# A change to a kernel

A Trainium2 kernel in raw Bass for eight cores. Each change is traced through the code before it is run; then its result is given, and at the end why.

## The inputs

From the reference program:

~~~python
kernel_name = 'mk_hybrid_d1_jaxref_r8_d144c7'
~~~

The reference program's inputs, by name, type and shape, before any split over the cores:

~~~text
L0_attn_a_x: float32 [4, 1024, 128]
L0_attn_a_ln1_w: float32 [128]
L0_attn_a_ln1_b: float32 [128]
L0_attn_a_ln2_w: float32 [128]
L0_attn_a_ln2_b: float32 [128]
L0_attn_a_time_decay: float32 [128]
L0_attn_a_time_first: float32 [128]
L0_attn_a_tmk: float32 [128]
L0_attn_a_tmv: float32 [128]
L0_attn_a_tmr: float32 [128]
L0_attn_a_att_kw: float32 [128, 128]
L0_attn_a_att_vw: float32 [128, 128]
L0_attn_a_att_rw: float32 [128, 128]
L0_attn_a_att_ow: float32 [128, 128]
L0_attn_a_f_tmk: float32 [128]
L0_attn_a_f_tmr: float32 [128]
L0_attn_a_f_kw: float32 [512, 128]
L0_attn_a_f_rw: float32 [128, 128]
L0_attn_a_f_vw: float32 [128, 512]
L0_attn_b_Wq: float32 [128, 128]
L0_attn_b_bq: float32 [128]
L0_attn_b_Wk: float32 [128, 128]
L0_attn_b_bk: float32 [128]
L0_attn_b_Wv: float32 [128, 128]
L0_attn_b_bv: float32 [128]
L0_attn_b_Wo: float32 [128, 128]
L0_attn_b_bo: float32 [128]
L0_attn_b_gamma: float32 [128]
L0_attn_b_beta: float32 [128]
L0_attn_b_rel_bias: float32 [16, 32, 32]
L0_ffn_gate: float32 [128, 8]
L0_ffn_W1: float32 [8, 128, 256]
L0_ffn_b1: float32 [8, 256]
L0_ffn_W2: float32 [8, 256, 128]
L0_ffn_b2: float32 [8, 128]
~~~

## The kernel

This version passes the check below. Parts that the changes do not touch are left out, as marked.

~~~python
from contextlib import ExitStack
from dataclasses import dataclass
import itertools
import numpy as np
import concourse.bass as bass
from concourse import mybir
F32 = mybir.dt.float32
BF16 = mybir.dt.bfloat16
F32R = mybir.dt.float32r
ALU = mybir.AluOpType
ACT = mybir.ActivationFunctionType
AX = mybir.AxisListType
P = 128
CORES = 8
B, T, C = 4, 1024, 128
PER_BATCH = CORES // B
NOWN = T // PER_BATCH
SLOTS = NOWN // P
TC = 256
NT = T // TC
CH = 512
NB = T // P
FB = 4
E, HB = 8, 2
NH, D = 16, 8
HG = 4
S = 32
SW = 20
EPS = 1e-5
NEG = -1.0e30
TERMS = 6
QK_ROWS = TERMS * D
REL0 = QK_ROWS
MASK0 = REL0 + 3 * SW
MAX0 = MASK0 + 2
MAX_PARTS = 2
ROWS = MAX0 + MAX_PARTS
KEY_ROWS = 64
VW = D + 1
# ... lines 40 to 44 left out
HALVES = 2
HQ, HS = NOWN // HALVES, SLOTS // HALVES
GROUPS = [(half, g) for half in range(HALVES) for g in range(HG)]
def banks_for_maxima(half):
    first = [[(j, slot, 0, CH, 0, False)] for j in range(HG) for slot in range(HS)] if half else []
# ... lines 50 to 52 left out
def packs_of_scores(half):
    pairs = [[[[(j, kb + i, 0, HQ, i * HQ) for i in range(2)] for j in (j0, j0 + 1)] for j0 in range(0, HG, 2)]
             for kb in range(0, 4 * half + 2, 2)]
    last = [[[(j, 4 * half + 2 + i, P, P, (j % 2) * HQ + i * P) for j in (j0, j0 + 1) for i in range(2)]
# ... lines 57 to 62 left out
PACKED = {
    "first": [("centre", P), ("mean", P), ("vecs", 22)],
# ... lines 65 to 68 left out
    "rel": [("rel", NH * S), ("grid_own", NOWN)],
# ... lines 70 to 72 left out
(LN1W, LN1B, LN2W, LN2B, DECAY, FIRST, TMK, TMV, TMR, FTMK, FTMR, GAM, BET, BO, BQ, BK,
 BV, C_EPS, C_EPS2, C_ONE) = range(20)
def build(nc, x, w, out):
    with ExitStack() as ctx:
        def sb(name, shape, dt=F32):
            return ctx.enter_context(nc.sbuf_tensor(name, shape, dt))
# ... lines 79 to 83 left out
        with ExitStack() as room:
            def product(name, shape):
                return room.enter_context(nc.sbuf_tensor(name, shape, F32R))
            HG_HI, HG_LO = (product(name, [P, NHG, HB, CH]) for name in ("gated_hi", "gated_lo"))
# ... lines 88 to 96 left out
        X = sb("X", [P, T])
        XP = sb("XP", [P, T])
        H = sb("H", [P, T + 1])
        cst, at_col = {}, {}
        for group, fields in PACKED.items():
            if group == "rel":
# ... lines 103 to 120 left out
        WIDE_BUFS = [(RS[1][:].rearrange("p a n -> p (a n)"), *(t[:].rearrange("p a n -> p (a n)").unsqueeze(1)
# ... lines 122 to 127 left out
        HGT, R = [work[:, i] for i in (0, 1)], [work[:, i] for i in (2, 3)]
        OWN_HGT, OWN_R = ([work[:, j, i, :].rearrange("p (k n) -> p k n", k=HB) for i in range(2)] for j in (2, 3))
        QL = sb("QL", [P, HG, HG, NOWN], BF16)
        QU = sb("QU", [P, HG, HG, HQ], BF16)
        KK = sb("KK", [P, HG, HG, T], BF16)
        VS = sb("VS", [P, HG, VG + 32])
        def words(ap):
            return ap.bitcast(F32) if ap.dtype != F32 else ap
        space = [[under_gated[:, :], GATED_WORDS, 0],
                 [work[:].rearrange("p a b c -> p (a b c)"), 4 * HB * CH, 0],
                 [words(KK[:].rearrange("p a b c -> p (a b c)")), HG * HG * T // 2, 0],
                 [words(QU[:].rearrange("p a b c -> p (a b c)")), HG * HG * NOWN // 4, 0],
                 [words(QL[:].rearrange("p a b c -> p (a b c)")), HG * HG * NOWN // 2, 0],
                 [VS[:].rearrange("p a b -> p (a b)"), HG * (VG + 32), 0]]
        def cut(where, n):
            ap, size, used = space[where]
            assert used + n <= size, (where, used, n, size)
            space[where][2] += n
            return ap[:, used:used + n]
        GATED, WORK, IN_KK, IN_QU, IN_QL, IN_VS = range(6)
        w1_raw = cut(IN_QL, E * HB * P).rearrange("p (e n) -> p e n", e=E)
        w2_raw = cut(IN_QL, E * HB * P).rearrange("p (e k n) -> p e k n", e=E, k=HB)
        REL_WORDS = 3 * NOWN // 2
        REL3 = [under_own[:, g * REL_WORDS:(g + 1) * REL_WORDS].bitcast(BF16).rearrange("p (a n) -> p a n", a=3)
                for g in range(HG)]
        c_rel = cut(IN_QU, NH * S + NOWN)
        rel, grid = c_rel[:, 0:NH * S], c_rel[:, NH * S:]
        RF = [cut(IN_QU, NOWN), cut(IN_QU, NOWN), rel, grid]
        H2 = cut(IN_VS, T + 1)
        LN2_BUFS = (under_h[:, T // 2:T // 2 + TC], under_h[:, T + T // 2:T + T // 2 + TC].unsqueeze(1),
                    under_h[:, T + T // 2 + TC:2 * T].unsqueeze(1), under_h[:, T // 2 + TC:T])
        block = ctx.enter_context(nc.Block())
        def vec(i):
            return at_col["vecs"][:, i:i + 1]
        def tile(t, c, first=0):
            return t[:, first + c * TC:first + (c + 1) * TC]
# ... lines 164 to 169 left out
        def load_packed(e, g):
            rows = S if g == "rel" else P
            dst = c_rel[0:S] if g == "rel" else cst[g][:, :]
            e.dma_start(dst, w[g][0:rows]).then_inc(s_c[g], 16)
        class Norm:
            def __init__(self, tag, n, src, dst, src_ready, banks, twice=False, affine=None, keep=None,
# ... lines 176 to 180 left out
                self.n, self.src, self.dst, self.src_ready, self.banks = n, src, dst, src_ready, banks
# ... lines 182 to 197 left out
            def pe_centre(self, e, c):
# ... lines 199 to 204 left out
                if self.own_first:
                    ps, blocks = (t.rearrange("p (a two n) -> p a two n", two=2, n=P) for t in (self.cent_ps(c), self.src(c)))
                    for side in range(2):
                        for k, part in enumerate(("centre_even", "centre_odd")):
                            m = e.matmul(ps[:, :, side, :], at_col[part], blocks[:, :, (side + k) % 2, :], start=(k == 0),
# ... lines 210 to 223 left out
            def act_scale(self, e, c):
# ... lines 225 to 229 left out
                if self.twice:
                    ins = e.activation(logs[:, 0, :], self.var_ps(c), ACT.Ln, scale=1.0 + EPS, bias=vec(C_EPS2))
                else:
                    ins = e.activation(logs[:, 0, :], self.var_ps(c), ACT.Ln, bias=vec(C_EPS))
                if self.keep:
                    ins = e.activation(logs[:, 1, :], self.var_ps(c), ACT.Ln, bias=vec(C_EPS))
# ... lines 236 to 238 left out
            def dve(self, e, c):
                e.wait_ge(self.scaled, self.base + c + 1)
                dst = self.dst(c)
                _, _, factors, plain = self.bufs[c % self.nb]
                if self.affine:
                    dst = plain
# ... lines 245 to 250 left out
            def act_affine(self, e, c):
                e.wait_ge(self.normed, self.base + c + 1)
                e.activation(self.dst(c), self.bufs[c % self.nb][3], ACT.Identity, scale=vec(self.affine[0]),
                             bias=vec(self.affine[1])).then_inc(self.affined, 1)
# ... lines 255 to 270 left out
        class TimeMix:
# ... lines 272 to 280 left out
            WM = cut(IN_KK, 6 * P).rearrange("p (m h n) -> p m h n", m=3, h=2)
# ... lines 282 to 297 left out
            def dve_prepare(self, e):
# ... lines 299 to 301 left out
                e.wait_ge(s_c["first"], 16)
# ... lines 303 to 307 left out
                for m in range(3):
                    e.tensor_scalar(self.WM[:, m, 0, :], kvr[:, m, :], vec(TMK + m), None, ALU.mult)
                    last = e.tensor_scalar(self.WM[:, m, 1, :], kvr[:, m, :], mix1[:, m:m + 1], None, ALU.mult)
                last.then_inc(self.weights, 1)
            def act_prepare(self, e):
                e.activation(small[:, 7:8], vec(DECAY), ACT.Exp).then_inc(self.decay, 1)
                e.wait_ge(self.decay, 1)
                e.activation(negw, small[:, 7:8], ACT.Copy, scale=-1.0).then_inc(self.decay, 1)
            def pe_kvr(self, e, c):
# ... lines 317 to 326 left out
                for m, ps in enumerate((self.k(c), self.v(c), self.r_ps)):
                    for half, src in enumerate((self.hi(H, c), self.lo(H, c))):
                        last = e.matmul(ps, self.WM[:, m, half, :], src, start=(half == 0), stop=(half == 1),
                                        skip_group_check=True)
                last.then_inc(self.kvr, 1)
# ... lines 332 to 340 left out
            def dve_exponents(self, e, c):
# ... lines 342 to 347 left out
                e.tensor_tensor_scan(self.hi(self.PPC, c), negw.to_broadcast([P, TC]), self.k(c),
                                     self.PPC[:, c * TC:c * TC + 1], ALU.add, ALU.max).then_inc(self.max, 1)
# ... lines 350 to 352 left out
                e.scalar_tensor_tensor(out=self.PM[c % 2], in0=self.k(c), scalar=u, in1=self.lo(self.PPC, c),
                                       op0=ALU.add, op1=ALU.max).then_inc(self.pm, 1)
# ... lines 355 to 358 left out
                e.scalar_tensor_tensor(out=ea[:, 3, :], in0=self.k(c), scalar=u, in1=self.PM[c % 2],
                                       op0=ALU.add, op1=ALU.subtract).then_inc(self.expo, 1)
            def pool_exponent(self, e, c):
                e.wait_ge(self.pm, c + 1)
                e.tensor_tensor(self.EA[c % 2][:, 2, :], self.lo(self.PPC, c), self.PM[c % 2],
                                ALU.subtract).then_inc(self.expo_pool, 1)
# ... lines 365 to 368 left out
            def dve_scans(self, e, c):
                ex = self.EA[c % 2]
                e.wait_ge(self.exped, c + 1)
                e.tensor_tensor(self.EV[c % 2], ex[:, 1, :], self.v(c), ALU.mult).then_inc(self.ev, 1)
                if c:
                    e.wait_ge(self.bb, c)
                e.tensor_tensor_scan(self.hi(self.BBC, c), ex[:, 0, :], ex[:, 1, :], self.BBC[:, c * TC:c * TC + 1],
                                     ALU.mult, ALU.add).then_inc(self.bb, 1)
# ... lines 377 to 379 left out
                e.tensor_tensor_scan(self.hi(self.AAC, c), ex[:, 0, :], self.EV[c % 2], self.AAC[:, c * TC:c * TC + 1],
                                     ALU.mult, ALU.add).then_inc(self.aa, 1)
                e.tensor_tensor(self.NV[c % 2], ex[:, 3, :], self.v(c), ALU.mult).then_inc(self.nv, 1)
            def pool_sums(self, e, c):
# ... lines 384 to 387 left out
                e.tensor_tensor(self.G3[c % 2], ex[:, 2, :], self.lo(self.BBC, c), ALU.mult).then_inc(self.den0, 1)
                e.wait_ge(self.den0, c + 1)
                e.tensor_tensor(self.G3[c % 2], self.G3[c % 2], ex[:, 3, :], ALU.add).then_inc(self.den, 1)
                e.wait_ge(self.aa, c + 1)
                e.tensor_tensor(self.G1[c % 2], ex[:, 2, :], self.lo(self.AAC, c), ALU.mult).then_inc(self.g, 1)
            def dve_den(self, e, c):
                e.wait_ge(self.sig, c + 1)
                e.wait_ge(self.den, c + 1)
                e.scalar_tensor_tensor(out=self.G3[c % 2], in0=self.SG[c % 2][:, 0, :], scalar=1.0, in1=self.G3[c % 2],
                                       op0=ALU.add, op1=ALU.mult).then_inc(self.num, 1)
                e.wait_ge(self.g, c + 1)
                e.wait_ge(self.nv, c + 1)
                e.tensor_tensor(self.NV[c % 2], self.NV[c % 2], self.G1[c % 2], ALU.add).then_inc(self.num, 1)
                e.wait_ge(self.num, 2 * c + 2)
                e.tensor_tensor(self.NV[c % 2], self.NV[c % 2], self.SG[c % 2][:, 1, :], ALU.mult).then_inc(self.numa, 1)
# ... lines 403 to 409 left out
            def dve_rw(self, e, c):
                e.wait_ge(self.inv, c + 1)
                e.wait_ge(self.numa, c + 1)
                e.tensor_tensor(self.G1[c % 2], self.NV[c % 2], self.RC[c % 2], ALU.mult).then_inc(self.rw, 1)
# ... lines 414 to 420 left out
            def dve_add(self, e, c):
                e.wait_ge(self.out, c + 1)
                e.tensor_tensor(tile(XP, c), self.o_ps, tile(XP, c), ALU.add).then_inc(self.added, 1)
        class ChannelMix:
# ... lines 425 to 437 left out
            def dve_prepare(self, e, _):
                e.wait_ge(s_c["cm"], 16)
                e.tensor_scalar(self.WR[:, 0, :], at_col["f_rw"], vec(FTMR), None, ALU.mult)
                e.tensor_scalar(self.WR[:, 1, :], at_col["f_rw"], mix1[:, 4:5], None, ALU.mult).then_inc(self.weights, 1)
            def dve_mix(self, e, c):
# ... lines 443 to 445 left out
                e.tensor_scalar(self.TK[c % 2], tile(H2, c), mix1[:, 3:4], None, ALU.mult).then_inc(self.tk, 1)
                e.wait_ge(self.tk, c + 1)
                e.scalar_tensor_tensor(out=self.XK[c % 2], in0=tile(H2, c, 1), scalar=vec(FTMK), in1=self.TK[c % 2],
                                       op0=ALU.mult, op1=ALU.add).then_inc(self.xk, 1)
            def pe_r(self, e, c):
                ln2.wait_done(e, c + 1)
                if c == 0:
                    e.wait_ge(self.weights, 1)
                    e.wait_ge(rel_read, HG)
# ... lines 455 to 475 left out
            def act_sigmoid(self, e, c):
# ... lines 477 to 485 left out
                e.activation(self.LG[c % 2], sg[:, 0, :], ACT.Ln, bias=vec(C_ONE)).then_inc(self.logged, 1)
                e.wait_ge(self.logged, c + 1)
                e.activation(self.LG[c % 2], self.LG[c % 2], ACT.Exp, scale=-1.0).then_inc(self.inv, 1)
            def dve_square(self, e, c):
                r = self.RL[c % 2][:, 0:2, :]
                e.wait_ge(self.relu, c + 1)
                e.tensor_tensor(r, r, r, ALU.mult).then_inc(self.sq_dve, 1)
            def pool_square(self, e, c):
                r = self.RL[c % 2][:, 2:4, :]
                e.wait_ge(self.relu, c + 1)
                e.tensor_tensor(r, r, r, ALU.mult).then_inc(self.sq_pool, 1)
            def pool_residual(self, e, c):
                e.wait_ge(tm.added, c + 1)
                e.tensor_tensor(tile(X, c), tile(X, c), tile(XP, c), ALU.add).then_inc(self.xs, 1)
# ... lines 500 to 511 left out
            def pool_sigmoid(self, e, c):
                t = self.SG[c % 2][:, 1, :]
                e.wait_ge(self.inv, c + 1)
                e.tensor_tensor(t, t, self.LG[c % 2], ALU.mult).then_inc(self.gate, 1)
            def dve_finish(self, e, c):
# ... lines 517 to 519 left out
                e.tensor_tensor(kv, self.o_ps, sigmoid, ALU.mult).then_inc(self.kv, 1)
                e.wait_ge(self.kv, c + 1)
                e.wait_ge(self.xs, c + 1)
                e.tensor_tensor(tile(X, c), kv, tile(X, c), ALU.add).then_inc(self.xa, 1)
# ... lines 524 to 533 left out
        class Experts:
# ... lines 535 to 568 left out
            def pe_logits(self, e, c):
# ... lines 570 to 573 left out
                if self is f1 and c == 2:
                    e.wait_ge(self.turned_s, self.q0 + 1)
# ... lines 576 to 583 left out
            def dve_gates(self, e, i):
# ... lines 585 to 589 left out
                AT, GATED = (gate_small[:, i:i + 2, 0:nb * E].rearrange("p k (b e) -> p k b e", e=E)
                             for i in (5, 7))
                top, first, diff, ratio, both = (gate_m[:, i, 0:nb] for i in (0, 1, 2, 3, 4))
# ... lines 593 to 617 left out
                elif part == 2:
                    e.wait_ge(self.expd, self.q0 + q + 1)
# ... lines 620 to 640 left out
            def pe_turn(self, e, q):
                e.wait_ge(self.parts, self.q0 + q + 1)
# ... lines 643 to 648 left out
            def dve_turned(self, e, q):
                e.wait_ge(self.turned, self.q0 + q + 1)
                e.tensor_copy(self.gates(q), self.turn_ps[q][:, 0:self.width]).then_inc(self.turned_s, 1)
            def pe_z(self, e, s):
# ... lines 653 to 662 left out
                ps = self.z_ps[s % 2]
# ... lines 664 to 669 left out
            def pe_spread(self, e, s):
                q, ex = divmod(s, E)
                e.wait_ge(self.turned_s, self.q0 + q + 1)
# ... lines 673 to 676 left out
            def act_relu(self, e, s):
# ... lines 678 to 681 left out
                for k in range(HB):
                    ins = e.activation(self.room.r[s % 2][:, k, :], self.z_ps[s % 2][:, k, :], ACT.Relu,
                                       bias=at_col["b1"][:, ex * HB + k:ex * HB + k + 1])
                ins.then_inc(self.relu, 1)
            def dve_gate(self, e, s):
# ... lines 687 to 691 left out
                e.tensor_tensor(self.room.gated[s % 2], self.room.r[s % 2],
                                self.g_ps.unsqueeze(1).to_broadcast([P, HB, self.width]), ALU.mult).then_inc(self.gated, 1)
# ... lines 694 to 703 left out
            def hid_lo_part(self, e, s, made):
                e.wait_ge(self.hid_hi, self.s0 + s + 1)
                e.tensor_tensor(self.room.lo[:, s % NHG], self.room.gated[s % 2], self.room.hi[:, s % NHG].bitcast(F32),
                                ALU.subtract).then_inc(made, 1)
# ... lines 708 to 713 left out
            def pe_y_hi(self, e, s):
# ... lines 715 to 720 left out
                if self is f1 and s < E and ex % HALF == 0:
# ... lines 722 to 733 left out
            def dve_add(self, e, q):
                xc = self.x[:, q * self.width:(q + 1) * self.width]
                e.wait_ge(self.y, self.s0 + (q + 1) * E)
                e.tensor_tensor(xc, self.y_ps(q), xc, ALU.add).then_inc(self.added, 1)
# ... lines 738 to 745 left out
        def dve_weights_lo(e, i):
            raw, hi, lo = weight_parts[i]
            e.wait_ge(w_hi, i + 1)
            e.tensor_tensor(lo, raw, hi.bitcast(F32), ALU.subtract).then_inc((w1_split, w2_split)[i // 2], 1)
        def dve_b2(e, _):
# ... lines 751 to 758 left out
            for k in range(2):
                step(e.scalar_tensor_tensor(out=b2t[:, :], in0=b2p[:, :], scalar=at_col["b2_at"][:, k:k + 1],
                                            in1=(full, b2t[:, :])[k], op0=ALU.mult, op1=ALU.add))
                step(e.tensor_copy(b2p[:, :], b2t[:, :]))
        rel_mm, rel_read = sem("rel_product"), sem("rel_copied")
        rel_chain, rel_done = sem("rel_chain"), sem("rel_parts")
        rel_bank = (6, 7, 5, 6)
        def pe_rel(e, g):
            if g == 0:
                e.wait_ge(s_c["rel"], 16)
            if g == 3:
                e.wait_ge(rel_read, 1)
            e.matmul(bank[rel_bank[g]], rel[0:S, g * P:(g + 1) * P], grid[0:S, :], start=True, stop=True).then_inc(rel_mm, 1)
        def act_rel(e, g):
            e.wait_ge(rel_mm, g + 1 if g < 2 else HG)
            e.activation(RF[g], bank[rel_bank[g]], ACT.Copy, scale=GRID_SCALE).then_inc(rel_read, 1)
        def pool_rel(e, n):
            g, i = divmod(n, 4)
            f, p3 = RF[g], REL3[g]
            if n == 0:
                e.wait_ge(f1.parts, 2)
            if i == 0:
                e.wait_ge(rel_read, g + 1)
                e.tensor_scalar(p3[:, 0, :], f, 1.0, 1.0, ALU.mult, ALU.mult).then_inc(rel_chain, 1)
                return
            e.wait_ge(rel_chain, 3 * g + i)
            if i == 1:
                e.tensor_tensor(f, f, p3[:, 0, :], ALU.subtract).then_inc(rel_chain, 1)
            elif i == 2:
                e.tensor_scalar(p3[:, 1, :], f, 1.0, 1.0, ALU.mult, ALU.mult).then_inc(rel_chain, 1)
            else:
                e.tensor_tensor(p3[:, 2, :], f, p3[:, 1, :], ALU.subtract).then_inc(rel_done, 1)
# ... lines 791 to 799 left out
        NM = [cut_work(HS * HG).rearrange("p (s j) -> p s j", s=HS) for _ in range(2)]
        NU = [cut_work(HS * HG).rearrange("p (s j) -> p s j", s=HS) for _ in range(2)]
        NMAX = MAX_PARTS * HG
        N3 = [cut_work(HS * NMAX // 2, BF16).rearrange("p (s r) -> p s r", s=HS) for _ in range(2)]
        MXT = [cut_work(HQ // 2, BF16) for _ in range(2)]
        RCP = [cut_work(HS * HG).rearrange("p (s j) -> p s j", s=HS) for _ in range(2)]
        in_h = [[under_h[:, T * i + q * CH:T * i + (q + 1) * CH] for i in range(2)] for q in range(HALVES)]
        K3 = [[a[:, 0:CH // 2].bitcast(BF16), a[:, CH // 2:].bitcast(BF16), b[:, 0:CH // 2].bitcast(BF16)] for a, b in in_h]
        ATT = [b[:, CH // 2:].rearrange("p (s c) -> p s c", s=HS) for _, b in in_h]
        Q3 = [cst[g][:, 0:3 * HQ // 2].bitcast(BF16).rearrange("p (a n) -> p a n", a=3) for g in ("tm", "cm")]
        XO, HO = XP[:, 0:NOWN], XP[:, NOWN:T]
        KF = XP[:, 0:CH]
        QF = [HO[:, (1 - h) * HQ:(2 - h) * HQ] for h in range(HALVES)]
        OS = [X[:, i * CH:i * CH + HQ] for i in range(2)]
        ATTT = H[:, 0:NOWN]
        a_names = ("own_x", "k_mm", "k_hi", "k_split", "q_mm", "q_f32", "q_split", "vs", "prep", "v_mm", "q0_ld", "q_ld", "q1_ld", "q2_ld",
                   "k_ld", "u_ld", "rel_ld", "u_rel_ld", "key_rows", "mask_rows", "ready", "free", "n3", "n3c", "mxt", "scores", "exps", "pv",
                   "os", "rc", "att_done", "bqs", "rel0_ld", "k_f32", "k_split_2", "q_split_2")
        A = {n: sem(f"at_{n}") for n in a_names}
# ... lines 819 to 825 left out
        entry = {3: [("centre", 1)], 5: [("variance", 1)], 8: [("norm", 1)], 9: [("values", 0)], 11: [("keys", 1)],
                 13: [("queries", 1)], 14: [("values", 1)], 17: [("bias", 0)]}
        events, made, late_maxima = [], [0], []
        def make_pieces(upto):
            while made[0] < min(upto, len(pieces)):
                n = made[0]
                events.extend((kind, 0, arg) for kind, arg in entry.get(n, ()))
# ... lines 833 to 872 left out
        RINGED = ("piece", "max", "keys", "queries", "bias", "turn_out", "turn_att", "proj")
# ... lines 874 to 879 left out
        last_ring = max(no for kind, _, _, no in numbered if kind in ("piece", "max"))
        bank_of = [RING[no % len(RING)] if no <= last_ring else LATE_BANK for no in range(n)]
        last_in_bank = {i: max(no for no in range(n) if bank_of[no] == i) for i in RING}
        body = 1 + max(i for i, ev in enumerate(numbered) if ev[0] == "scores")
        tails = {name: [ev for ev in numbered[body:] if ev[0] in kinds] for name, kinds in (
            ("pe", ("pv", "turn_out", "turn_att", "proj")), ("dve", ("turn_out", "turn_att", "proj")), ("act", ("copy_out",)))}
        by_act = ('max', 'keys', 'queries')
        ringed = [ev for ev in numbered if ev[0] in RINGED]
# ... lines 888 to 894 stand in the diff
        unit_no = {unit: n for n, unit in enumerate(UNITS)}
        PVB = bank[1]
        s_ps = (pair[1], pair[3])
# ... lines 898 to 905 stand in the diff
            e.wait_ge(w2_split, 2)
            keys = KK[REL0:REL0 + KEY_ROWS, :, :, :].rearrange("p a b n -> p (a b) n")
            e.dma_start(keys, w["key_rows"].unsqueeze(1).to_broadcast([KEY_ROWS, NH, T])).then_inc(A["key_rows"], 16)
            mask_rows(e, QL, 0, NOWN, A["mask_rows"])
            for g in range(HG - 1):
                sp_lower_bias(e, g)
        def sp_lower_bias(e, g):
# ... lines 913 to 921 stand in the diff
            e.activation(bqs, vec(BQ), ACT.Copy, scale=SCALE).then_inc(A["bqs"], 1)
        def pool_attention_early(e):
            ln3.wait_normed(e, NT)
            e.memset(VS[:, :, VG:VG + 32], 0.0)
            e.memset(VS[:, :, 0:VG].rearrange("p g (k w) -> p g k w", w=VW)[:, :, :, D:VW], 1.0).then_inc(A["prep"], 1)
        own = at_col["own"]
        other_x = cut_work(NOWN).rearrange("p (s n) -> p s n", n=P)
        def pool_own_x(e):
            e.wait_ge(f1.added, 2)
            d, two = (t.rearrange(r, n=P, **k) for t, r, k in (
                (XO, "p (s n) -> p s n", {}), (X[:, :], "p (s two n) -> p s two n", {"two": 2})))
            e.tensor_scalar(d, two[:, :, 0, :], own[:, 0:1], 1.0, ALU.mult, ALU.mult).then_inc(A["own_x"], 1)
            e.tensor_scalar(other_x, two[:, :, 1, :], own[:, 1:2], 1.0, ALU.mult, ALU.mult).then_inc(A["own_x"], 1)
            e.wait_ge(A["own_x"], 2)
            e.tensor_tensor(d, d, other_x, ALU.add).then_inc(A["own_x"], 1)
        wq = at_col["wqkv"].rearrange("p (m n) -> p m n", m=3)
        def pe_keys(e, h, ps=k_first, made=A["k_mm"]):
            if h == 0:
                e.wait_ge(s_c["at"], 16)
            ln4.wait_done(e, h + 1)
            e.matmul(ps, wq[:, 1, :], H[:, h * CH:(h + 1) * CH], start=True, stop=True).then_inc(made, 1)
        def act_keys(e, h, ps=k_first, made=(A["k_mm"], 1)):
            e.wait_ge(*made)
# ... lines 945 to 963 stand in the diff
            e.wait_ge(split, 2)
            e.tensor_tensor(k3[2], KF, k3[1], ALU.subtract).then_inc(split, 1)
        def pe_queries(e, h, ps=q_first, made=A["q_mm"]):
            ln4.wait_done(e, h + 1)
            own_h = H[:, h * CH:(h + 1) * CH].rearrange("p (s two n) -> p s two n", two=2, n=P)[:, :, 0, :]
            e.matmul(ps[:, 0:HQ], wq[:, 0, :], own_h, start=True, stop=True).then_inc(made, 1)
        def act_queries(e, h, ps=q_first, made=(A["q_mm"], 1)):
            if h == 0:
                e.wait_ge(A["bqs"], 1)
# ... lines 973 to 994 stand in the diff
            for i in range(NB // HALVES):
                b = h * NB // HALVES + i
                m = e.matmul(PVB[:, i * P:(i + 1) * P], H[:, b * P:(b + 1) * P], wq[:, 2, :],
                             start=True, stop=True, skip_group_check=True)
            m.then_inc(A["v_mm"], 1)
        def act_values(e, h):
            e.wait_ge(A["prep"], 1)
            e.wait_ge(A["v_mm"], h + 1)
            for i in range(NB // HALVES):
                b = h * NB // HALVES + i
                dst = VS[:, :, b * HG * VW:(b + 1) * HG * VW].rearrange("p g (j w) -> p g j w", w=VW)[:, :, :, 0:D]
                src = PVB[:, i * P:(i + 1) * P].rearrange("p (g j d) -> p g j d", g=HG, j=HG)
                ins = e.activation(dst, src, ACT.Copy)
            ins.then_inc(A["vs"], 1)
        bias_out = small[:, 7:8]
        def sp_keys(e, h):
            if h == 0:
                e.wait_ge(A["key_rows"], 16)
            for p in range(3):
                if p == 0:
                    e.wait_ge(A["k_hi"], h + 1)
                else:
                    e.wait_ge(A[("k_split", "k_split_2")[h]], p + 1)
                for r in [r for r in range(TERMS) if K_PARTS[r] == p]:
                    dst = KK[r:QK_ROWS:TERMS].rearrange("p a b n -> p (a b) n")[:, :, h * CH:(h + 1) * CH]
                    e.dma_start(dst, K3[h][p]).then_inc(A["k_ld"], 16)
        def lower_queries(h):
            return QL[:, :, :, h * HQ:(h + 1) * HQ]
        def query_rows(e, h, p, dst, loaded):
            if p == 0:
                e.wait_ge(A["q_f32"], h + 1)
            else:
                e.wait_ge(A[("q_split", "q_split_2")[h]], p + 1)
            for r in [r for r in range(TERMS) if Q_PARTS[r] == p]:
                e.dma_start(dst[r:QK_ROWS:TERMS].rearrange("p a b n -> p (a b) n"), Q3[h][:, p, :]).then_inc(loaded, 16)
# ... lines 1030 to 1038 stand in the diff
            query_rows(e, 0, 1, lower_queries(0), A["q2_ld"])
        def sp_upper_queries(e):
            for p in range(3):
                query_rows(e, 1, p, QU, A["u_ld"])
        def sp_maxima(e, u):
            half, g = GROUPS[u]
            e.wait_ge(A["mxt"], u + 1)
            for dst in (lower_queries(half)[MAX0:ROWS, g], QU[MAX0:ROWS, g])[:1 + half]:
                e.dma_start(dst, MXT[u % 2][0:NMAX, :]).then_inc(nm_ld[u], 16)
        def query_columns(half, g, j, upper, q0, n):
            return (QU[:, g, j] if upper else lower_queries(half)[:, g, j])[:, q0:q0 + n]
        def pe_first_piece(e, i):
            e.wait_ge(A["key_rows"], 16)
            e.wait_ge(A["mask_rows"], 16)
            e.wait_ge(A["rel0_ld"], 16 * 3)
            e.wait_ge(A["k_ld"], 16 * 6)
# ... lines 1055 to 1061 stand in the diff
            f1.wait_hid_lo(e, f1.steps - 1)
            dve_attention(e, numbered[:1])
        def pe_attention_items(e, items):
            for kind, u, arg, no in items:
                half, g = GROUPS[u]
                if kind in RINGED:
                    bk = bank[bank_of[no]]
                    before = [k for k in range(no) if bank_of[k] == bank_of[no]]
                    if before:
                        e.wait_ge(*slot_free(before[-1]))
                if kind == "piece":
                    if no == 1:
                        e.wait_ge(f1.gated, f1.steps)
                    if no == 2:
                        e.wait_ge(f1.added, 2)
                    if (half, g, arg) == (0, 1, 0):
                        e.wait_ge(A["rel_ld"], 16 * 3 * (HG - 1))
                    if (half, g, arg) == (1, 0, 0):
                        e.wait_ge(A["q1_ld"], 16 * 6)
# ... lines 1081 to 1087 stand in the diff
                    m.then_inc(A["ready"], 1)
                elif kind == "max":
                    e.wait_ge(A["n3"], u + 1)
                    for i in range(HS):
                        m = e.transpose(bk.bitcast(BF16)[0:NMAX, i * P:(i + 1) * P], N3[u % 2][:, i, :], at_col["ident16"])
                    m.then_inc(A["ready"], 1)
                elif kind == "centre":
                    ln4.pe_centre(e, arg)
                elif kind == "variance":
                    ln4.pe_var(e, arg)
                elif kind == "keys":
                    pe_keys(e, arg, bk, A["ready"])
                elif kind == "queries":
# ... lines 1101 to 1103 left out
                elif kind == "bias":
                    e.matmul(bk[:, 0:1], at_col["wo"], vec(BV), start=True, stop=True).then_inc(A["ready"], 1)
                elif kind == "scores":
# ... lines 1107 to 1112 left out
                    ps = s_ps[no_unit % 2][:, b, :]
                    for j, kb, q0, n, c0 in PACKS[half][k][i][b]:
                        masked = kb >= 4 * half and kb % 2 == 0
                        m = e.matmul(ps[:, c0:c0 + n], KK[0:ROWS, g, j, kb * P:(kb + 1) * P],
                                     query_columns(half, g, j, kb >= 4, q0, n)[0:ROWS], start=True, stop=not masked,
                                     skip_group_check=True)
                        if masked:
                            m = e.matmul(ps[:, c0:c0 + P], at_col["ident16"],
                                         at_col["mask_t"], start=False, stop=True, skip_group_check=True)
                    m.then_inc(A["scores"], 1)
                elif kind == "pv":
# ... lines 1124 to 1130 left out
                    for i, b, j, kb, q0, n, c0 in sorted(parts, key=lambda p: (p[3], p[2])):
                        v0 = (kb * HG + j) * VW
                        m = e.matmul(PVB[32 * j:32 * j + 32, q0:q0 + n], VS[:, g, v0:v0 + 32],
# ... lines 1134 to 1150 left out
                elif kind == "proj":
                    e.wait_ge(*slot_free(item_of["turn_att", u, half]))
                    e.matmul(bk[:, 0:HQ], at_col["wo"], ATTT[:, half * HQ:(half + 1) * HQ], start=True, stop=True)\
                        .then_inc(A["ready"], 1)
        def dve_attention(e, items):
            for kind, u, arg, no in items:
                half, g = GROUPS[u]
                if kind in RINGED and kind not in by_act:
                    bk = bank[bank_of[no]]
                    e.wait_ge(A["ready"], no + 1)
                if kind == "piece":
                    for i, (j, slot, k0, n, c0, masked) in enumerate(ITEMS[half][arg]):
                        dst = (NU if k0 >= CH else NM)[u % 2][:, slot, j:j + 1]
                        if masked:
                            if no >= 2:
                                e.wait_ge(A["free"], freed[no - 2])
                            ins = e.tensor_tensor_reduce(dump[no % 2][i][:, 0:n], bk[:, c0:c0 + n], at_col["mask"][:, CH - n:],
                                                         1.0, 1e8 * NEG, ALU.add, ALU.max, dst)
                        else:
                            ins = e.tensor_reduce(dst, bk[:, c0:c0 + n], AX.X, ALU.max)
                    ins.then_inc(A["free"], 1)
                elif kind == "part":
                    dve_max_part(e, u, arg)
                elif kind == "norm":
                    ln4.dve(e, arg)
                elif kind == "bias":
                    e.tensor_tensor(bias_out, bk[:, 0:1], vec(BO), ALU.add).then_inc(A["free"], 1)
# ... lines 1178 to 1187 left out
                elif kind == "turn_out":
                    v = bk[:, 0:HQ].rearrange("p (s j w) -> p s j w", s=HS, j=HG)
                    e.reciprocal(RCP[u % 2].unsqueeze(3), v[:, :, :, D:VW]).then_inc(A["rc"], 1)
                    e.wait_ge(A["rc"], u + 1)
                    o = ATT[half][:, :, g * 32:(g + 1) * 32].rearrange("p s (j d) -> p s j d", j=HG)
                    e.tensor_tensor(o, v[:, :, :, 0:D], RCP[u % 2].unsqueeze(3).to_broadcast([P, HS, HG, D]),
                                    ALU.mult).then_inc(A["free"], 1)
                elif kind == "turn_att":
                    e.tensor_copy(ATTT[:, half * HQ:(half + 1) * HQ], bk[:, 0:HQ]).then_inc(A["free"], 1)
                elif kind == "proj":
                    e.wait_ge(A["own_x"], 3)
                    e.scalar_tensor_tensor(out=tile(XO, half), in0=bk[:, 0:HQ], scalar=bias_out, in1=tile(XO, half),
                                           op0=ALU.add, op1=ALU.add).then_inc(A["att_done"], 1)
                    e.wait_ge(A["att_done"], 1 + sum(v < u for v in done_with.values()))
                    e.sem_inc(A["free"], 1)
        def dve_max_part(e, u, i):
# ... lines 1204 to 1207 left out
            if i == 0:
                e.wait_ge(*slot_free(last_item[u]))
                if u >= 2:
                    e.wait_ge(A["mxt"], u - 1)
# ... lines 1212 to 1215 left out
            elif i == 1:
                e.tensor_scalar(part[0], nm, -1.0, None, ALU.mult).then_inc(n3c, 1)
            elif i == 2:
                e.scalar_tensor_tensor(out=part[1], in0=nm, scalar=-1.0, in1=part[0], op0=ALU.mult,
                                       op1=ALU.subtract).then_inc(A["n3"], 1)
        last_item = [item_of["piece", u, len(ITEMS[half]) - 1] for u, (half, _) in enumerate(GROUPS)]
        def act_attention(e, items):
            for kind, u, arg, no in items:
                if kind == "max":
                    if u >= 2:
                        e.wait_ge(nm_ld[u - 2], 16 * (1 + GROUPS[u - 2][0]))
                    e.wait_ge(A["ready"], no + 1)
                    e.activation(MXT[u % 2][0:NMAX, :], bank[bank_of[no]].bitcast(BF16)[0:NMAX, 0:HQ], ACT.Copy)\
                        .then_inc(A["mxt"], 1)
                elif kind == "keys":
                    act_keys(e, arg, bank[bank_of[no]], (A["ready"], no + 1))
                elif kind == "queries":
                    act_queries(e, arg, bank[bank_of[no]], (A["ready"], no + 1))
# ... lines 1234 to 1249 left out
                elif kind == "copy_out":
# ... lines 1251 to 1256 left out
                    e.activation(OS[u % 2], PVB[:, 0:HQ], ACT.Copy).then_inc(A["os"], 1)
# ... lines 1258 to 1265 left out
        f1 = Experts("f1", XP[:, :], T, CH, ln3, X[:, :], (1, 0), (4, 5), (5, 5), Room(HGT, R, HG_HI, HG_LO),
                     lambda e, s: e.wait_ge((tm.added, cm.relu)[s], NT),
                     lambda e, q: (ln2, ln3)[q].wait_normed(e, NT))
        def ln4_ready(e, c):
            e.wait_ge(s_c["at"], 16)
            e.wait_ge(f1.turned_s, 2)
            e.wait_ge(f1.added, c + 1)
        ln4 = Norm("ln4", HALVES, lambda c: chunk(X, c), lambda c: chunk(H, c), ln4_ready,
# ... lines 1274 to 1278 left out
        ln5 = Norm("ln5", NOWN // TC, lambda c: tile(XO, c), lambda c: tile(H, c, NOWN), ln5_ready, (4, 1), after=ln3)
# ... lines 1280 to 1284 left out
        f2 = Experts("f2", H[:, NOWN:2 * NOWN], NOWN, TC, ln5, XO, (0, 1), (4, 5), (4, 5),
                     Room(OWN_HGT, OWN_R, OWN_HI, OWN_LO), lambda e, s: e.wait_ge(A["exps"], len(UNITS) - 1 + s), f2_y_free,
                     after=f1, pool_steps=())
        stored = sem("stored")
        @block.sync
        def _(e):
            e.dma_start(tile(X, 0), tile(x, 0)).then_inc(s_x[0], 16)
            load_packed(e, "first")
# ... lines 1293 to 1296 left out
            e.dma_start(w1_raw, w["W1"]).then_inc(s_w1, 16)
            load_packed(e, "cm")
            load_packed(e, "rel")
            e.dma_start(w2_raw, w["W2"]).then_inc(s_w2, 16)
            for g in ("bits", "at"):
                load_packed(e, g)
# ... lines 1303 to 1310 stand in the diff
            sp_upper_queries(e)
            for u in range(2, len(GROUPS)):
                sp_maxima(e, u)
            for c in range(NOWN // TC):
                e.wait_ge(f2.added, f2.q0 + c + 1)
                e.dma_start(tile(out, c), tile(XO, c)).then_inc(stored, 16)
            e.wait_ge(stored, 16 * (NOWN // TC))
# ... lines 1318 to 1320 left out
        def second(stage, first=1):
            return lambda e, c: stage(e, first + c)
# ... lines 1323 to 1334 left out
        def _(e):
            e.preload_act_table_set("natural_log_exp_and_others")
            e.wait_ge(s_c["first"], 16)
            tm.act_prepare(e)
            act_attention_early(e)
            for stage, c in woven(
# ... lines 1341 to 1347 left out
                    (ln3.act_scale, 54.38, 63.84, 77.47, 91.58), (f1.act_hi, 56.02, 65.30, 78.93, 94.50),
                    (f1.act_gate_exp, 67.86, 97.24),
                    (f1.act_relu, 70.66, 75.83, 80.37, 83.32, 86.88, 89.48, 93.35, 94.83, 100.42, 102.52, 108.99, 111.67, 113.77, 118.30, 119.74, 124.97),
                    (f1.act_hid_hi, 81.52, 84.47, 85.93, 90.63, 92.40, 95.98, 101.57, 103.67, 108.04, 110.14, 112.82, 116.35, 124.02, 126.12, 127.90, 130.31),
                    (ln4.act_square, 111.09), (ln4.act_scale, 114.92), (ln4.act_affine, 117.30), (act_keys, 120.89),
                    (act_queries, 121.47), (act_query_rows, 121.48)):
                stage(e, c)
            ln4.act_square(e, 1)
            ln4.act_scale(e, 1)
            ln4.act_affine(e, 1)
# ... lines 1358 to 1365 left out
        def _(e):
            e.memset(H[:, 0:1], 0.0)
            e.memset(H2[:, 0:1], 0.0).then_inc(padded, 1)
            f1.pool_zero(e)
            for stage, c in woven(
# ... lines 1371 to 1377 stand in the diff
            pool_own_x(e)
            e.wait_ge(f1.turned, 2)
            f2.pool_zero(e)
            f2.pool_lo(e, 0)
            for stage, c in woven(
# ... lines 1383 to 1386 left out
        def _(e):
            e.wait_ge(s_c["first"], 16)
            for stage, c in woven(
# ... lines 1390 to 1395 left out
                    (f1.pe_logits, 55.84, 65.30, 78.93, 94.29),
                    (f1.pe_z, 69.08, 73.61, 75.17, 77.26, 81.67, 85.33, 88.79, 91.30, 96.26, 98.10, 101.72, 104.29, 111.78, 114.70, 118.16, 121.98),
                    (f1.pe_turn, 76.55, 104.03),
                    (f1.pe_spread, 78.64, 81.09, 84.20, 87.64, 90.17, 92.68, 94.65, 100.42, 105.67, 108.04, 110.41, 114.48, 117.01, 121.76, 124.74, 128.15),
                    (f1.pe_y_hi, 83.05, 86.71, 87.86, 93.36, 94.87, 99.48, 103.10, 105.89, 110.63, 116.08, 117.23, 120.83, 125.12, 127.22, 129.00, 131.41),
                    (f1.pe_y_lo, 84.87, 90.39, 92.90, 95.80, 97.64, 100.64, 106.82, 107.28, 113.16, 123.36, 123.82, 124.28, 126.63, 130.63, 132.34, 132.80),
                    (pe_first_piece, 131.40), (ln4.pe_centre, 108.69), (ln4.pe_var, 113.62), (pe_keys, 119.54), (pe_queries, 120.40)):
# ... lines 1403 to 1413 left out
        def _(e):
            tm.dve_prepare(e)
            for stage, c in woven(
# ... lines 1417 to 1419 left out
                    (tm.dve_rw, 27.88, 41.32, 45.04, 53.05), (tm.dve_add, 30.48, 42.84, 52.68, 54.85),
                    (ln2.dve, 35.75, 47.41, 56.17, 63.99), (cm.dve_mix, 38.30, 48.55, 57.31, 65.31),
                    (cm.dve_square, 43.18, 54.25, 63.17, 73.68), (cm.dve_finish, 49.54, 58.44, 71.49, 81.26),
                    (ln3.dve, 55.35, 64.81, 78.44, 92.89),
                    (f1.dve_gates, 66.13, 68.85, 70.89, 72.26, 95.51, 98.23, 100.27, 102.01),
# ... lines 1425 to 1431 stand in the diff
                    (dve_tail, 2.71, 3.97, 5.63), (second(ln5.dve), 9.35),
                    (second(f2.dve_gates, 4), 10.39, 13.69, 14.62, 15.35), (second(f2.dve_turned), 18.06),
                    (f2.dve_gate, 3.36, 4.63, 6.77, 8.74, 9.78, 13.08, 16.77, 18.33, 19.66, 20.99, 22.32, 23.81, 25.14, 26.47, 27.80, 29.13),
                    (dve_low_parts, 6.05, 7.38, 8.13, 11.86, 12.47, 17.38, 18.94, 20.27, 21.60, 23.09, 24.42, 25.75, 27.08, 28.41, 29.74, 30.49),
                    (f2.dve_add, 31.10, 31.63)):
# ... lines 1437 to 1448 left out
def shape_constants(s):
# ... lines 1450 to 1456 left out
    after = np.where(np.arange(P)[None, :] > np.arange(P)[:, None], NEG, 0.0).astype(np.float32)
# ... lines 1458 to 1460 left out
    keys = np.zeros((KEY_ROWS, T), np.float32)
    for p in range(3):
        keys[p * SW:(p + 1) * SW, :T // 2] = m[:T // 2, :SW].T
        keys[p * SW:(p + 1) * SW, T // 2:] = m[T // 2:, S - SW:].T
    keys[MAX0 - REL0:MAX0 - REL0 + MAX_PARTS] = 1.0
    if s:
        keys = keys.reshape(KEY_ROWS, SLOTS, 2, P)[:, :, ::-1].reshape(KEY_ROWS, T)
    queries = np.zeros((2, NOWN + HQ), np.float32)
    for i in range(2):
        if s == 0:
            keys[MASK0 - REL0 + i].reshape(SLOTS, 2, P)[i::2, 1] = NEG
        for q0 in (0, NOWN):
            queries[i, q0 + i * P:q0 + (i + 1) * P] = 1.0
    return {
# ... lines 1475 to 1481 left out
        "mask_t": bf16_bits(after.T), "key_rows": bf16_bits(keys), "query_rows": bf16_bits(queries),
    }
def layouts(inp):
    a = {k: np.asarray(v) for k, v in inp.items()}
    def by_width(m):
        return m.reshape(NH, D, -1).transpose(1, 0, 2).reshape(m.shape)
    def side(*parts):
        return np.concatenate(parts, axis=1)
    A, Bt, F = "L0_attn_a_", "L0_attn_b_", "L0_ffn_"
# ... lines 1491 to 1493 left out
    return {
# ... lines 1495 to 1505 left out
        "rel": a[Bt + "rel_bias"].reshape(HG, HG, S, S).transpose(2, 0, 3, 1).reshape(S, NH * S),
# ... lines 1507 to 1509 left out
def core_inputs(inputs):
# ... lines 1511 to 1513 left out
    for core in range(CORES):
# ... lines 1515 to 1518 left out
        for name in ("W1", "W2", "key_rows", "query_rows"):
# ... lines 1520 to 1539 left out
~~~

## The check

Each version is built for the chip and then run in the instruction-level simulator with its race detector on. The run must end, and the outputs must be finite and agree with the reference within bounds. A version can fail by a data race, a semaphore race, a deadlock, NaN or inf, wrong values, a read of memory that it has not written, or a refusal by the build. The simulator fills memory that was never written with NaN and refuses most reads of bytes that still belong to an earlier tile.

## Change 1, to the kernel above

~~~diff
--- before.py
+++ after.py
@@ -888,7 +888,7 @@
         freed = list(itertools.accumulate(kind not in by_act for kind, *_ in ringed))
         def slot_free(no):
             kind, u, _, _ = ringed[no]
-            return {"max": (A["mxt"], u + 1), "keys": (A["k_f32"], 1), "queries": (A["q_f32"], 2)}.get(kind, (A["free"], freed[no]))
+            return {"max": (A["mxt"], u + 1), "keys": (A["k_f32"], 2), "queries": (A["q_f32"], 2)}.get(kind, (A["free"], freed[no]))
         pack_no = {}
         for u, k, _ in UNITS:
             pack_no.setdefault((u, k), len(pack_no))
@@ -898,8 +898,8 @@
         k_first, q_first = bank[5], bank[1]
         rel_rows = [slice(REL0 + p * SW, REL0 + (p + 1) * SW) for p in range(3)]
         def mask_rows(e, dst, q0, n, loaded):
-            e.dma_start(dst[MASK0:MAX0].rearrange("p a b n -> p (a b) n"),
-                        w["query_rows"][:, q0:q0 + n].unsqueeze(1).to_broadcast([2, NH, n])).then_inc(loaded, 16)
+            rows = dst[MASK0:MAX0].rearrange("p a b n -> p (a b) n")
+            e.dma_start(rows, w["query_rows"][:, q0:q0 + n].unsqueeze(1).to_broadcast([2, rows.shape[1], n])).then_inc(loaded, 16)
         def sp_attention_early(e):
             ln3.wait_normed(e, NT)
             e.wait_ge(w1_split, 2)
@@ -913,9 +913,9 @@
             e.wait_ge(rel_done, g + 1)
             for p in range(3):
                 e.dma_start(QL[rel_rows[p], g, :, :], REL3[g][0:SW * HG, p, :]).then_inc(A["rel_ld" if g else "rel0_ld"], 16)
-        def sp_upper_bias(e):
-            mask_rows(e, QU, NOWN, HQ, A["u_rel_ld"])
-            for g in range(HG):
+        def sp_upper_bias(e, first, last):
+            mask_rows(e, QU[:, first:last], NOWN, HQ, A["u_rel_ld"])
+            for g in range(first, last):
                 for p in range(3):
                     e.dma_start(QU[rel_rows[p], g, :, :], REL3[g][(S - SW) * HG:, p, HQ:]).then_inc(A["u_rel_ld"], 16)
         def act_attention_early(e):
@@ -945,19 +945,10 @@
             e.activation(K3[h][0], ps, ACT.Identity, bias=vec(BK)).then_inc(A["k_hi"], 1)
             if h:
                 e.wait_ge(A["k_split"], 3)
-                e.activation(KF, ps, ACT.Identity, bias=vec(BK)).then_inc(A["k_f32"], 1)
-        def dve_keys(e, _):
-            k3, split = K3[0], A["k_split"]
-            e.wait_ge(A["k_hi"], 1)
-            e.scalar_tensor_tensor(out=KF, in0=k_first, scalar=vec(BK), in1=k3[0], op0=ALU.add,
-                                   op1=ALU.subtract).then_inc(split, 1)
-            e.wait_ge(split, 1)
-            e.tensor_copy(k3[1], KF).then_inc(split, 1)
-            e.wait_ge(split, 2)
-            e.tensor_tensor(k3[2], KF, k3[1], ALU.subtract).then_inc(split, 1)
-        def pool_keys(e):
-            k3, split = K3[1], A["k_split_2"]
-            e.wait_ge(A["k_f32"], 1)
+            e.activation(KF, ps, ACT.Identity, bias=vec(BK)).then_inc(A["k_f32"], 1)
+        def pool_keys(e, h):
+            k3, split = K3[h], A[("k_split", "k_split_2")[h]]
+            e.wait_ge(A["k_f32"], h + 1)
             e.tensor_tensor(KF, KF, k3[0], ALU.subtract).then_inc(split, 1)
             e.wait_ge(split, 1)
             e.tensor_scalar(k3[1], KF, 1.0, 1.0, ALU.mult, ALU.mult).then_inc(split, 1)
@@ -973,22 +964,14 @@
             e.wait_ge(*made)
             e.activation(Q3[h][:, 0, :], ps[:, 0:HQ], ACT.Identity, bias=bqs, scale=SCALE)
             e.activation(QF[h], ps[:, 0:HQ], ACT.Identity, bias=bqs, scale=SCALE).then_inc(A["q_f32"], 1)
-        def dve_queries(e, _):
-            q3, split = Q3[0], A["q_split"]
-            e.wait_ge(A["q_f32"], 1)
-            e.tensor_tensor(QF[0], QF[0], q3[:, 0, :], ALU.subtract).then_inc(split, 1)
+        def pool_split_queries(e, h):
+            q3, split = Q3[h], A[("q_split", "q_split_2")[h]]
+            e.wait_ge(A["q_f32"], h + 1)
+            e.tensor_tensor(QF[h], QF[h], q3[:, 0, :], ALU.subtract).then_inc(split, 1)
             e.wait_ge(split, 1)
-            e.tensor_copy(q3[:, 1, :], QF[0]).then_inc(split, 1)
+            e.tensor_scalar(q3[:, 1, :], QF[h], 1.0, 1.0, ALU.mult, ALU.mult).then_inc(split, 1)
             e.wait_ge(split, 2)
-            e.tensor_tensor(q3[:, 2, :], QF[0], q3[:, 1, :], ALU.subtract).then_inc(split, 1)
-        def pool_split_queries(e):
-            q3, split = Q3[1], A["q_split_2"]
-            e.wait_ge(A["q_f32"], 2)
-            e.tensor_tensor(QF[1], QF[1], q3[:, 0, :], ALU.subtract).then_inc(split, 1)
-            e.wait_ge(split, 1)
-            e.tensor_scalar(q3[:, 1, :], QF[1], 1.0, 1.0, ALU.mult, ALU.mult).then_inc(split, 1)
-            e.wait_ge(split, 2)
-            e.tensor_tensor(q3[:, 2, :], QF[1], q3[:, 1, :], ALU.subtract).then_inc(split, 1)
+            e.tensor_tensor(q3[:, 2, :], QF[h], q3[:, 1, :], ALU.subtract).then_inc(split, 1)
         def pe_values(e, h):
             if h:
                 e.wait_ge(A["vs"], 1)
@@ -1030,9 +1013,13 @@
         def act_query_rows(e, _):
             query_rows(e, 0, 0, lower_queries(0), A["q0_ld"])
         def pool_queries(e):
+            pool_keys(e, 0)
+            pool_split_queries(e, 0)
             query_rows(e, 0, 2, lower_queries(0), A["q_ld"])
-            pool_keys(e)
-            pool_split_queries(e)
+            for n in range(4 * (HG - 1), 4 * HG):
+                pool_rel(e, n)
+            pool_keys(e, 1)
+            pool_split_queries(e, 1)
             for p in range(3):
                 query_rows(e, 1, p, lower_queries(1), A["q1_ld"])
         def sp_queries(e):
@@ -1055,7 +1042,7 @@
             e.wait_ge(A["q0_ld"], 16 * 3)
             e.wait_ge(A["q_ld"], 16)
             e.wait_ge(A["q2_ld"], 16 * 2)
-            e.wait_ge(A["k_split"], 1)
+            e.wait_ge(A["k_f32"], 1)
             e.wait_ge(A["q_f32"], 1)
             pe_attention_items(e, numbered[:1])
         def dve_first_piece(e, i):
@@ -1081,7 +1068,7 @@
                     if (half, g, arg) == (1, 0, HG * HS):
                         e.wait_ge(A["k_ld"], 16 * 12)
                         e.wait_ge(A["u_ld"], 16 * 6)
-                        e.wait_ge(A["u_rel_ld"], 16 * 3 * HG + 16)
+                        e.wait_ge(A["u_rel_ld"], 16 * 3 * HG + 32)
                     for j, slot, k0, n, c0, _ in ITEMS[half][arg]:
                         m = e.matmul(bk[:, c0:c0 + n], query_columns(half, g, j, k0 >= CH, slot * P, P)[0:MAX0],
                                      KK[0:MAX0, g, j, k0:k0 + n], start=True, stop=True, skip_group_check=True)
@@ -1303,8 +1290,9 @@
             sp_attention_early(e)
             sp_keys(e, 0)
             sp_queries(e)
+            sp_upper_bias(e, 0, 2)
             sp_lower_bias(e, HG - 1)
-            sp_upper_bias(e)
+            sp_upper_bias(e, 2, HG)
             sp_maxima(e, 0)
             sp_keys(e, 1)
             sp_maxima(e, 1)
@@ -1371,7 +1359,7 @@
                     (tm.pool_exponent, 18.68, 24.88, 29.47, 40.31), (tm.pool_sums, 22.69, 31.95, 34.93, 46.59),
                     (cm.pool_residual, 30.97, 44.44, 53.19, 55.75), (cm.pool_sigmoid, 42.02, 52.29, 61.69, 75.70),
                     (cm.pool_square, 42.94, 54.25, 63.17, 73.50), (f1.pool_lo, 56.50, 65.78, 79.41, 94.98),
-                    (pool_rel, 103.58, 104.36, 105.74, 106.52, 107.72, 108.50, 109.88, 110.66, 111.86, 112.64, 114.02, 114.80, 116.00, 116.78, 118.16, 118.94)):
+                    (pool_rel, 103.58, 104.36, 105.74, 106.52, 107.72, 108.50, 109.88, 110.66, 111.86, 112.64, 114.02, 114.80)):
                 stage(e, c)
             pool_attention_early(e)
             pool_queries(e)
@@ -1425,7 +1413,7 @@
                     (f1.dve_turned, 77.02, 104.57),
                     (f1.dve_gate, 79.08, 82.03, 84.64, 88.19, 90.61, 93.23, 99.13, 100.87, 106.75, 108.54, 111.02, 115.06, 117.45, 123.32, 126.61, 129.02),
                     (f1.dve_hid_lo, 83.17, 85.78, 87.05, 91.75, 94.37, 97.09, 103.43, 104.91, 109.68, 112.16, 113.92, 118.59, 125.34, 127.75, 130.16, 131.43),
-                    (dve_first_piece, 133.00), (f1.dve_add, 107.94, 133.46), (ln4.dve, 116.27), (dve_keys, 121.62), (dve_queries, 124.46)):
+                    (dve_first_piece, 133.00), (f1.dve_add, 107.94, 133.46), (ln4.dve, 116.27)):
                 stage(e, c)
             dve_attention(e, numbered[1:body])
             for stage, c in woven(
~~~

### Trace

1. The hunks, in the diff's order.
 - `slot_free`: the "keys" entry goes from `k_f32` 1 to 2.
 - `mask_rows`: the broadcast count is taken from `rows.shape[1]`.
 - `sp_upper_bias(e, first, last)`: writes only planes `first:last` of `QU`, and increments `u_rel_ld`.
 - `act_keys`: `KF` is written for both halves, with one `k_f32` increment each.
 - `dve_keys` is removed and `pool_keys(e, h)` serves both halves (`KF`, `K3[h]`, `k_split`, `k_split_2`).
 - `dve_queries` is removed and `pool_split_queries(e, h)` serves both halves (`QF[h]`, `Q3[h]`).
 - `pool_queries`: half 0 splits, then `pool_rel` 12 to 15, then half 1.
 - `pe_first_piece`: waits on `k_f32` 1 instead of `k_split` 1.
 - The piece wait on `u_rel_ld` goes from 16·3·HG+16 to +32.
 - SP order: `sp_upper_bias(0, 2)`, `sp_lower_bias(3)`, `sp_upper_bias(2, 4)`.
 - `pool_rel` list cut from 16 to 12 entries; `dve_keys` and `dve_queries` leave the DVE list.

2. `k_f32` counts. `act_keys(0)` raises it to 1 and `act_keys(1)` to 2. The only ringed "keys" item is ("keys", 1), so its bank is free at 2, which matches `slot_free`. `pool_keys(h)` waits for h+1. In half 1 ACT still waits for `k_split` 3 before it overwrites `KF`; Pool's three increments in `pool_keys(0)` supply them, the third on the last reader of `KF`. This count closes.

3. Is bank 5 free for the first piece? The DVE read of `k_first` is gone. Both remaining readers are ACT activations, and `k_f32` sits on the second. The Trainium skill's PSUM page says ScalarE's queue is strict FIFO and engine-attached increments fire on completion, so `wait_ge(A["k_f32"], 1)` covers the reads.

4. Does ACT's new write to `KF` = `XP[:, 0:512]` meet older readers? `pe_keys(0)` follows `ln4.wait_done(e, 1)`, and `ln4_ready` waits for `f1.added` 1, which needs every y of chunk 0 and hence its z products. ACT waits on `k_mm` after that. `pool_own_x` writes `XO`, the same columns, but only after `pool_keys(1)` and after Pool's own wait for `q_split_2` 3, whose increment comes later on Pool than `pool_keys(1)`. No fault appears here.

5. Operands of the new Pool work. `tensor_tensor` and `tensor_scalar` on SBUF, with fp32 and bf16 operands, are the forms the half 1 functions already used; no PSUM operand reaches Pool. `pool_split_queries(0)` waits for `q_f32` 1 and gives three increments of `q_split`; SP waits for 2 (p=1), Pool's own DMA for 3 (p=2). Counts agree.

6. Shapes and totals. For `QL` the count is 4·4 = 16 = NH as before. For `QU[:, 0:2]` and `QU[:, 2:4]` it is 8. The `u_rel_ld` total is 2 mask DMAs plus 4·3 bias DMAs, 14·16 = 224; the wait is 16·12+32 = 224. It waits for the full total.

7. Deadlock in the new Pool order? Pool blocks on `k_f32` 1, whose source is the ACT woven list through PE `pe_keys(0)`. That chain needs `ln4` chunk 0, not `rel_done` 4. `pool_rel(12)` needs `rel_read` 4 from ACT, and `rel_mm` 4 from PE. SP's `sp_lower_bias(3)` waits for `rel_done` 4, which Pool gives after half 0's splits. No printed wait closes a cycle.

8. Where do the bias sources lie, now that `pool_rel` g=3 runs late? Space IN_QU holds HG·HG·NOWN/4 = 2048 words. The cuts are `c_rel` with NH·S+NOWN = 512+512 words, then two cuts of 512: 2048 in all, so the left-out lines can take none. Thus `rel` is words 0 to 511, `grid` 512 to 1023, `RF[0]` 1024 to 1535, `RF[1]` 1536 to 2047. With `RF = [cut, cut, rel, grid]`, `RF[2]` is words 0 to 511 and `RF[3]` words 512 to 1023.

9. The planes of `QU`: shape [P, 4, 4, 256] in bf16 gives 1024 elements, or 512 words, a plane. Plane 0 is `RF[2]`, plane 1 is `RF[3]`, plane 2 is `RF[0]`, plane 3 is `RF[1]`.

10. What does `sp_upper_bias(e, 0, 2)` write? First `QU[:, 0:2]` on partitions MASK0 to MAX0−1, that is 108 and 109. Then `QU[rel_rows[p], g, :, :]` for g = 0, 1 on partitions 48 to 107. For g=1 these bytes are `RF[3]`.

11. Who still uses `RF[3]`? `pool_rel(12)` reads f, 13 reads and writes it (`e.tensor_tensor(f, f, p3[:, 0, :], ...)`), 14 and 15 read it, on all 128 partitions since `act_rel` fills all of them. Only 15 raises `rel_done` to 4.

12. Does anything hold SP until then? `sp_attention_early` runs `sp_lower_bias` for g = 0, 1, 2, so SP has seen `rel_done` 3. `sp_keys(0)` waits for `k_hi` 1 and `k_split` 2 and 3. `sp_queries` is `query_rows(e, 0, 1, ...)`, which waits for `q_split` 2. All those Pool increments come before `pool_rel(12)` in Pool's program. `sp_upper_bias` has no wait of its own. The wait for `rel_done` 4 stands in `sp_lower_bias(HG - 1)`, now issued after it; in the old order it came first.

13. Plane 0 closes: `rel_done` 3 covers Pool's last read of `RF[2]`, and PE's reads of `rel` precede `rel_read` 3. Planes 2 and 3 come after `rel_done` 4. Only plane 1 stays open.

14. Could timing or the other direction order it? Pool does not wait for `u_rel_ld` before steps 12 to 15, so neither side waits for the other. SP passes at `q_split` 2, when Pool still has the last query subtraction, a q DMA and the four `pool_rel` operations ahead. The DMA write and Pool's read-modify-write of partitions 48 to 109 are unordered on every schedule, and would probably also overlap in time. `REL3[3]` would then hold bits of the queries' bias.

15. Weighing: the semaphore totals, the banks, the key and query splits and the Pool order close. The early write of `QU` plane 1 over the live `RF[3]` is unordered in the program itself, so the race detector is expected to report it before any output is compared. Wrong values would be a later consequence of the same overlap. The forecast is a data race between SP's DMA and Pool.

Verdict before the run: it fails with a data race (chance of passing: 4 in 100).

### Result

The version failed with a data race.

~~~text
RaceCondition: Single-core race (core 0)
WRITE(QU) without proper synchronization with prior op READ(QU) which is Pool instruction #62, but this WRITE is only synchronized with Pool instructions through #59. The current op is SDMA packets on HWDGE queue of SP (qSPDynamicHW) engines 0,1 (#32 on engine 0).
Prior Instruction I-953 :  PL TensorScalarPtr wait:S[rel_copied]>=4 out=[dt.bfloat16@under_own_gated_set+4608:[[6144, 128], [1, 512]]] in=[dt.float32@QU_set+512:[[2048, 128], [1, 512]], 1, 1] op0=AluOpType.mult reverse0=False op1=AluOpType.mult reverse1=False apply_transpose=False is_tensor_scalar_addr=False is_scalar_tensor_tensor=False is_tensor_tensor_scan=False negate_second_output=False  update:S[rel_chain]++1
Current Instruction I-95 :  SP DMACopy out=[dt.bfloat16@QU_set+442368:[[4096, 2], [256, 8], [1, 256]]] in=[dt.bfloat16@in_query_rows_set+512:[[768, 2], [0, 8], [1, 256]]] queue=qSPDynamicHW mode=Copy oob_is_err=True cce_op=AluOpType.bypass single_packet=False ant_dge_precooked=True  update:S[at_u_rel_ld]+=16
~~~

## Trying a fix

Steps 8 to 12 found it. I-95 is the mask DMA of `sp_upper_bias(e, 0, 2)`: 442368/4096 is partition 108, two partitions, eight rows. I-953, Pool #62, is `pool_rel(12)` reading `RF[3]` at `QU` word 512, plane 1. With `RF[3]` left in plane 1, a repair must hold that plane until `rel_done` 4; plane 0 may stay early.

~~~diff
--- before.py
+++ after.py
@@ -1291,7 +1291,7 @@
             sp_keys(e, 0)
             sp_queries(e)
-            sp_upper_bias(e, 0, 2)
+            sp_upper_bias(e, 0, 1)
             sp_lower_bias(e, HG - 1)
-            sp_upper_bias(e, 2, HG)
+            sp_upper_bias(e, 1, HG)
             sp_maxima(e, 0)
             sp_keys(e, 1)
~~~

The early call now writes only plane 0, `RF[2]`, whose last Pool read is covered by `rel_done` 3. Planes 1 to 3, mask and bias, follow the wait for `rel_done` 4. There are still 2 mask and 12 bias DMAs, so the 224 on `u_rel_ld` holds; mask counts become 4 and 12. The risk is a second race around the moved key or query splits that this one hid, though the trace found their counts closed. Chance of passing: 88 in 100.

The patched version passed the check.

The run confirms that, with planes 1 to 3 after the wait for `rel_done` 4, no race is left in the simulator; the patched version was not run on a chip. The patch cures the fault and gives up the early mask and bias rows of plane 1. Plane 2, whose `RF[0]` is finished at `rel_done` 1, and the mask rows of plane 3 wait longer than needed; the bias rows of plane 3 come from `REL3[3]` and need `rel_done` 4.

## Why change 1 failed

The rule comes from the code and the message: a write to reused bytes needs an order after every earlier access to them, here Pool's accesses up to `pool_rel(15)`. Before the change, `sp_lower_bias(e, HG - 1)`, with its wait for `rel_done` 4, stood before every mask and bias write to `QU`. The change also moved `pool_rel` 12 to 15 behind Pool's half 0 splits, so SP's wait for `q_split` 2 does not cover them either.

A chip would be exposed too: the DMA can overwrite inputs of `REL3[3]`, and n = 13 can write Pool results over new rows of plane 1. That was not run.

The trace in hindsight. The forecast was right, and by the real cause. Steps 8 to 12 decided it and hold, and the message's "through #59" against #62 fits step 14. Step 3 took the first piece to use bank 5, though `RING` is left out, so that point rested on a guess. The totals in step 6 recount to 14·16 = 224. The patched version keeps the key and query splits, the Pool order and the new counts, so its pass settles the doubts of steps 2 to 7 for the simulator.

To carry over. When a DMA is issued earlier and its target shares bytes with scratch buffers, map each target plane to its scratch buffer and check that the waits already passed cover that buffer's last access; a wait inside a call that now comes later protects nothing before it.
